# A change to a kernel

A Trainium2 kernel in raw Bass. Each change is traced through the code before it is run; then its result is given, and at the end why.

## The inputs

The reference program's inputs, by name, type and shape:

~~~text
x: float32 [2, 2048, 512]
ctx_768: float32 [2, 128, 384]
g_xattn: float32 [2]
g_ffn: float32 [2]
L0_xattn_Wq: float32 [512, 512]
L0_xattn_bq: float32 [512]
L0_xattn_Wkv: float32 [1024, 384]
L0_xattn_bkv: float32 [1024]
L0_xattn_Wo: float32 [512, 512]
L0_xattn_bo: float32 [512]
L0_ffn_w_router: float32 [512]
L0_ffn_W_qkv: float32 [1536, 512]
L0_ffn_W_out: float32 [512, 512]
L0_ffn_g1: float32 [512]
L0_ffn_g2: float32 [512]
L0_ffn_W1: float32 [1365, 512]
L0_ffn_W2: float32 [1365, 512]
L0_ffn_W3: float32 [512, 1365]
L1_xattn_Wq: float32 [512, 1024]
L1_xattn_Wk: float32 [384, 1024]
L1_xattn_Wv: float32 [384, 1024]
L1_xattn_Wo: float32 [1024, 512]
L1_xattn_bo: float32 [512]
L1_ffn_w1: float32 [2048, 512]
L1_ffn_conv_w: float32 [2048, 1, 3]
L1_ffn_conv_b: float32 [2048]
L1_ffn_w2: float32 [512, 2048]
~~~

## The kernel

This version passes the check below. Parts that the changes do not touch are left out, as marked.

~~~python
from contextlib import ExitStack, contextmanager
import numpy as np
import concourse.bass as bass
from concourse import mybir
ALU = mybir.AluOpType
ACT = mybir.ActivationFunctionType
AX = mybir.AxisListType
F32 = mybir.dt.float32
F32R = mybir.dt.float32r
BF16 = mybir.dt.bfloat16
I8 = mybir.dt.int8
I32 = mybir.dt.int32
P = 128
NB = 2
S = 2048
D = 512
KD = D // P
# ... lines 18 to 21 left out
TILE = 512
SUB = TILE // P
LAPS = S // TILE
STEPS = NB * LAPS
HG = 4
GROUPS = H // HG
CAP = 256
# ... lines 29 to 33 left out
MC = DH2 // P
# ... lines 35 to 42 left out
    def sem(name):
        handles.append(nc.alloc_semaphore(name=prefix + name))
        return handles[-1]
# ... lines 46 to 48 left out
def need(eng, sem, value):
    if not (isinstance(value, int) and value <= 0):
        eng.wait_ge(sem, value)
def wait_apart(eng, sem, value, passed):
    eng.wait_ge(sem, value)
    eng.sem_inc(passed, 1)
def run_steps(eng, step, ahead, front=1):
    for s in range(front):
        step(s // 2, s % 2)
    pairs = (STEPS - front - ahead) // 2
    with eng.Fori(0, pairs) as i:
        if front == 1:
            step(i, 1)
            step(i + 1, 0)
        else:
            step(i + 1, 0)
            step(i + 1, 1)
    for s in range(front + 2 * pairs, STEPS):
        step(s // 2, s % 2)
def is_last(lap, par, n):
    return isinstance(lap, int) and 2 * lap + par >= STEPS - n
def tile_view(x):
    return x.rearrange("(b n c p) d -> b n p c d", b=NB, c=SUB, p=P)
def constants(nc, ctx, io):
    c = {}
    def sb(name, shape, dt):
        c[name] = ctx.enter_context(nc.sbuf_tensor(name, shape, dt))
        return c[name]
    ident, identb = sb("ident", [P, P], F32), sb("identb", [P, P], BF16)
    ones = sb("ones", [P, P], F32)
    pick = sb("pick", [P, HG, P], BF16)
    half = sb("minus_half", [P, SUB], F32)
    graw, gates = sb("gates_raw", [P, 4], F32), sb("gates", [P, 4], F32)
    made, loaded = ctx.enter_context(nc.semaphore("const_made")), ctx.enter_context(nc.semaphore("gates_loaded"))
# ... lines 83 to 111 left out
    sb = lambda n, s, d: ctx.enter_context(nc.sbuf_tensor(L["name"] + n, s, d))
# ... lines 113 to 116 left out
        sb = lambda n, s: ctx.enter_context(nc.sbuf_tensor(L["name"] + n, s, F32))
        inner, MT = L["inner"], L["inner"] // P
        self.io, self.L, self.ps = io, L, ps
# ... lines 120 to 130 left out
        io, L = self.io, self.L
# ... lines 132 to 181 left out
def attention(nc, io, cst, L, context=None):
    dh, inner = L["dh"], L["inner"]
    QT = inner // P
# ... lines 185 to 187 left out
    scale = float(dh) ** -0.5
    tg = cst["gates"][:, L["gate"]:L["gate"] + 1]
    with stage_semaphores(nc, name) as sem, ExitStack() as ctx:
        sb = lambda n, s, d=F32: ctx.enter_context(nc.sbuf_tensor(name + n, s, d))
# ... lines 192 to 194 left out
        X = sb("x", [P, SUB, D])
        R = [sb(f"res{i}", [P, SUB, D]) for i in range(2)]
        xt = [sb(f"xT{i}", [P, KD, P]) for i in range(2)]
        xh, xl = sb("xT_high", [P, KD, TILE], F32R), sb("xT_low", [P, KD, TILE], F32R)
# ... lines 199 to 218 left out
            am = sb("amax", [P, SUB])
# ... lines 220 to 228 left out
        TX = ctx.enter_context(nc.psum_tensor(name + "TX", [P, KD, P], F32))
# ... lines 230 to 234 left out
        sp_passed, dve_passed = sem("sp_passed"), sem("dve_passed")
        x_in, r_in = sem("x_in"), [sem(f"r_in{i}") for i in range(2)]
        wq_hi, wq_lo = sem("wq_high"), sem("wq_low")
        stored = [sem(f"stored{i}") for i in range(2)]
        wo_ok, bo_ok, m2z = sem("wo_scaled"), sem("bo_scaled"), sem("m2_zeroed")
        ln_st, ln_mv, ln_var, ln_rs, ln_x = (sem(n) for n in ("ln_stats", "ln_mv", "ln_var", "ln_rstd", "ln_x"))
        x_tr, x_te, x_hi, x_lo = sem("x_transposed"), sem("xT_kept"), sem("xT_high"), sem("xT_low")
# ... lines 242 to 245 left out
        z_mm, pv, z_r, o_ok = sem("z_made"), sem("pv_made"), sem("rz_ready"), sem("oT_ready")
# ... lines 247 to 251 left out
        x_dr, out_dr = tile_view(io[L["x"]]), tile_view(io[L["out"]])
# ... lines 253 to 288 left out
            def store(lap, par):
                n = 2 * lap + par
                wait_apart(sp, p_done, SUB * (n + 1), sp_passed)
                sp.dma_start(out_dr[par, lap], R[par][:, :, :]).then_inc(stored[par], 16)
                if post == "route":
                    sp.dma_start(tile_view(io["xn2_d"])[par, lap], N2[par][:, :, :]).then_inc(stored[par], 16)
                    sp.dma_start(io["scores_d"].rearrange("(b n c p) -> b n p c", b=NB, c=SUB, p=P)[par, lap],
                                 rt[par][:, :], allow_slow_non_contiguous=True).then_inc(stored[par], 16)
                else:
                    sp.dma_start(padded_tile_view(io["xq_d"])[par, lap], N2[par][:, :, :]).then_inc(stored[par], 16)
                    sp.dma_start(io["rs_d"][:, 1:S + 1].rearrange("b (n c p) -> b n p c", c=SUB, p=P)[par, lap],
                                 rt[par][:, :], allow_slow_non_contiguous=True).then_inc(stored[par], 16)
            def step(lap, par):
                n = 2 * lap + par
                wait_apart(sp, stored[par], 48 * (lap + 1), sp_passed)
                sp.dma_start(R[par][:, :, :], x_dr[par, lap]).then_inc(r_in[par], 16)
                if not is_last(lap, par, 3):
                    wait_apart(sp, x_tr, SUB * (n + 3), sp_passed)
                    load_x(lap + 1 + par, par ^ 1)
                if not (isinstance(lap, int) and n == 0):
                    store(lap - 1 + par, par ^ 1)
# ... lines 310 to 341 left out
            def step(lap, par):
                n = 2 * lap + par
                first = isinstance(lap, int) and n == 0
                for c in range(SUB):
                    if c == 1 and not is_last(lap, par, 2):
                        ln_rstd(n + 2)
                    if c == SUB - 1 and not is_last(lap, par, 2):
                        for i in range(SUB - 1):
                            low_x(n + 2, i)
                    if not first:
                        post_rstd(n - 1, c)
                    if c == SUB - 1 and not is_last(lap, par, 2):
                        low_x(n + 2, SUB - 1)
                    if c < 2:
                        if c == 0:
                            pool.wait_ge(r_in[par], 16 * (lap + 1))
                        for i in (2 * c, 2 * c + 1):
                            pool.tensor_tensor(R[par][:, i, :], R[par][:, i, :], bo[:, :], ALU.add)\
                                .then_inc(biased, 1)
# ... lines 361 to 365 left out
            def keep_xT(n, c):
                act.wait_ge(x_tr, SUB * n + c + 1)
                need(act, x_lo, SUB * n + c - 1)
                act.activation(xt[c % 2][:, :, :], TX[:, :, :], ACT.Copy).then_inc(x_te, 1)
                act.wait_ge(x_te, SUB * n + c + 1)
                if c == 0:
                    need(act, q_mm, QT * n)
                act.activation(xh[:, :, c * P:(c + 1) * P], xt[c % 2][:, :, :], ACT.Copy).then_inc(x_hi, 1)
# ... lines 374 to 446 left out
            def project_out(n, par, c, part, parts):
                if part == 0:
                    pe.wait_ge(o_ok, QT * (n + 1))
                for k in range(part * QT // parts, (part + 1) * QT // parts):
                    mm = pe.matmul(PJ[:, :], oT[par][:, k, c * P:(c + 1) * P], wo[:, k, :],
                                   start=k == 0, stop=k == QT - 1)
                if part == parts - 1:
                    mm.then_inc(w_mm, 1)
# ... lines 455 to 552 left out
        def _(dve):
# ... lines 554 to 567 left out
            def add_out(n, lap, par, c):
                dve.wait_ge(w_mm, SUB * n + c + 1)
                dve.wait_ge(biased, SUB * n + c + 1)
                dve.tensor_tensor(R[par][:, c, :], PJ[:, :], R[par][:, c, :], ALU.add).then_inc(fin, 1)
                dve.wait_ge(fin, SUB * n + c + 1)
                dve.bn_stats(st2[:, c, :], R[par][:, c, :]).then_inc(p_st, 1)
                wait_apart(dve, p_st, SUB * n + c + 1, dve_passed)
                dve.bn_aggr(mv2[:, c, :], st2[:, c, :]).then_inc(p_mv, 1)
                dve.wait_ge(p_mv, SUB * n + c + 1)
                dve.tensor_scalar(var2[:, c:c + 1], mv2[:, c, 1:2], LN_EPS, None, ALU.add).then_inc(p_var, 1)
# ... lines 578 to 589 left out
            def quantise(n, lap, par, c):
                k = SUB * n + c + 1
                dve.wait_ge(p_rs, k)
                if c == 0:
                    dve.wait_ge(stored[par], 48 * (lap + 1))
                dve.tensor_scalar(xn[:, :], R[par][:, c, :], mv2[:, c, 0:1], rstd2[:, c:c + 1],
                                  ALU.subtract, ALU.mult).then_inc(p_xn, 1)
                dve.wait_ge(p_xn, k)
                dve.tensor_reduce(am[:, c:c + 1], xn[:, :], AX.X, ALU.max, apply_absolute_value=True)\
                   .then_inc(p_am, 1)
                dve.wait_ge(p_am, k)
                dve.tensor_scalar(rt[par][:, c:c + 1], am[:, c:c + 1], 1e-5, 1.0 / 127, ALU.max, ALU.mult)\
                   .then_inc(p_ra, 1)
                dve.wait_ge(p_ra, 2 * k - 1)
                dve.reciprocal(ra[:, c:c + 1], rt[par][:, c:c + 1]).then_inc(p_ra, 1)
                dve.wait_ge(p_ra, 2 * k)
                dve.tensor_scalar(N8[:, :], xn[:, :], ra[:, c:c + 1], None, ALU.mult).then_inc(p_i8, 1)
                dve.wait_ge(p_i8, k)
                dve.tensor_copy(N2[par][:, c, :], N8[:, :]).then_inc(p_done, 1)
# ... lines 609 to 650 left out
            def step(lap, par):
                n = 2 * lap + par
                first = isinstance(lap, int) and n == 0
# ... lines 654 to 707 left out
WH = WP // 2
WW = DH2 * D // P // WH
def weight_buffers(nc, ctx, sem, mean):
    sb = lambda n, s, d=F32: ctx.enter_context(nc.sbuf_tensor("W_" + n, s, d))
# ... lines 712 to 737 left out
    dve.tensor_scalar(wb["mean"][:, :], wb["sums"][:, :], 1.0 / (DH2 * D), 1e-5, ALU.mult, ALU.max)\
# ... lines 739 to 741 left out
def round_piece(act, wb, i):
    act.wait_ge(wb["loaded"][i % 2], 16 * (WH + i // 2 + 1))
    act.activation(wb["raw"][i % 2][:, :], wb["raw"][i % 2][:, :], ACT.Identity, bias=wb["magic"][:, :],
                   scale=wb["inv"][:, i // WH:i // WH + 1]).then_inc(wb["rounded"], 1)
# ... lines 746 to 757 left out
def choose_tokens(nc, io, cst, idx, xs, base, prefetch, context):
    NC = S // P
    ON_ACT = 6
    with stage_semaphores(nc, "B_") as sem, ExitStack() as ctx:
        sb = lambda n, s, d=F32: ctx.enter_context(nc.sbuf_tensor("B_" + n, s, d))
# ... lines 763 to 766 left out
        before, places = sb("before", [P, P]), sb("places", [P, CAP])
# ... lines 768 to 772 left out
        loaded, rows, turned, cols = sem("consts"), sem("rows"), sem("turned"), sem("cols")
# ... lines 774 to 778 left out
        with nc.Block() as block:
# ... lines 780 to 847 left out
            def _(act):
                def compare(b):
                    for i, c in enumerate(range(NC - ON_ACT, NC)):
                        n = b * NC + c
                        for side, (cols_, scale, bias, sign) in enumerate((
# ... lines 853 to 855 left out
                            act.activation(ahead[:, cols_], s_row[:, b, cols_], ACT.Relu, bias=bias[:, n:n + 1],
                                           scale=scale).then_inc(relus, 1)
# ... lines 858 to 860 left out
                        done = b * ON_ACT + i
# ... lines 862 to 880 left out
def choice_layer(nc, io, cst, context, mean):
    NS = NB * HALVES
    HD = D // H
    QT = D // P
    scale = float(HD) ** -0.5
    tgf = cst["gates"][:, 2:3]
    with stage_semaphores(nc, "C_") as sem, ExitStack() as ctx:
        sb = lambda n, s, d=F32: ctx.enter_context(nc.sbuf_tensor("C_" + n, s, d))
# ... lines 889 to 906 left out
        ss, rs = sb("ss", [P, NS]), sb("rs", [P, NS])
# ... lines 908 to 929 left out
        stat, ve, sc, out, turned, kept = (sem("1" + n) for n in ("stat", "var", "rstd", "normed", "turned", "hT"))
# ... lines 931 to 979 left out
        units = [(b, j) for b in range(NB) for j in range(QT)]
# ... lines 981 to 986 left out
        kz_h, kz_l, m_mm, m_mx, m_hi, m_lo, m_tr, m_te, s_mm, s_ex, pv, z_r, o_ok, m2z = (sem("2" + n) for n in names)
# ... lines 988 to 991 left out
        with nc.Block() as block:
# ... lines 993 to 999 left out
            def _(pe):
                identb = cst["identb"]
# ... lines 1002 to 1017 left out
                for n, (b, j) in enumerate(units):
                    k = (kzh[n % 2], kzl[n % 2])
                    toks = slice(b * CAP, (b + 1) * CAP)
# ... lines 1021 to 1079 left out
            def _(dve):
                def maxima(n):
# ... lines 1082 to 1084 left out
                    dve.tensor_reduce(mx[:, 1, :], PS[:, MB + 1:MB + 3, :].rearrange("p i (g x) -> p (i g) x", x=CAP),
                                      AX.X, ALU.max).then_inc(m_mx, 1)
# ... lines 1087 to 1095 left out
                for n, (b, j) in enumerate(units):
# ... lines 1097 to 1101 left out
                    dve.tensor_tensor(oT[:, j, b * CAP:(b + 1) * CAP], OB, rz[:, :], ALU.mult).then_inc(o_ok, 1)
# ... lines 1103 to 1105 left out
        stat, ve, sc, out, turned, kept = (sem("3" + n) for n in ("stat", "var", "rstd", "normed", "turned", "hT"))
        with nc.Block() as block:
# ... lines 1108 to 1116 left out
            def _(pe):
                pe.matmul(PS[:, 0, 0:WP], cst["ones"][:, :], wb["tot"][:, :], start=True, stop=True)\
                  .then_inc(wb["spread"], 1)
# ... lines 1120 to 1126 left out
            def _(dve):
                weight_means(dve, wb, PS[:, 0, 0:WP])
                for n in range(NS):
                    dve.wait_ge(made, n + 1)
                    dve.tensor_tensor(xs[:, n, :], PS[:, 4 + n, :], xs[:, n, :], ALU.add).then_inc(added, 1)
                    dve.scalar_tensor_tensor(out=base[:, n, :], in0=PS[:, 4 + n, :], scalar=tgf, in1=base[:, n, :],
                                             op0=ALU.mult, op1=ALU.add).then_inc(based, 1)
# ... lines 1134 to 1140 left out
            def _(act):
                for k in range(KD):
                    act.wait_ge(turned, k + 1)
                    act.activation(hT[:, k, :], PS[:, k, :], ACT.Copy).then_inc(kept, 1)
        made1, made2, silu, gated, made3, summed, put = (sem("4" + n) for n in (
            "gate_made", "up_made", "silu", "gated", "down_made", "summed", "scattered"))
        with ExitStack() as c4:
            sg = c4.enter_context(nc.sbuf_tensor("C_silu", [P, 2, SEL], F32))
            with nc.Block() as block:
                @block.sync
                def _(sp):
# ... lines 1152 to 1155 left out
                    for i in range(2):
                        sp.wait_ge(wb["stored"][i], 16 * WP // 2)
                @block.tensor
                def _(pe):
                    for m in range(MF):
# ... lines 1161 to 1163 left out
                        for wt, z, done in ((w1, 0, made1), (w2, 2, made2)):
# ... lines 1165 to 1167 left out
                            mm.then_inc(done, 1)
# ... lines 1169 to 1177 left out
                def _(act):
                    for m in range(MF):
# ... lines 1180 to 1183 left out
                        act.activation(sg[0:w, m % 2, :], PS[0:w, m % 2, :], ACT.Silu).then_inc(silu, 1)
# ... lines 1185 to 1187 left out
                def _(dve):
                    for m in range(MF):
                        w = min(P, DFF - m * P)
                        dve.wait_ge(silu, m + 1)
                        dve.wait_ge(made2, m + 1)
                        dve.tensor_tensor(gT[0:w, m, :], PS[0:w, 2 + m % 2, :], sg[0:w, m % 2, :], ALU.mult)\
# ... lines 1194 to 1196 left out
                    for n in range(NS):
                        dve.wait_ge(made3, n + 1)
                        dve.scalar_tensor_tensor(out=base[:, n, :], in0=PS[:, 4 + n, :], scalar=tgf, in1=base[:, n, :],
                                                 op0=ALU.mult, op1=ALU.add).then_inc(summed, 1)
# ... lines 1201 to 1205 left out
                                                base[:, n, :], None).then_inc(put, 16)
                    pool.wait_ge(put, 16 * NS)
def shape_constants():
    i = np.arange(P)
    tok = np.zeros((P, NB * S // P, 2), np.float32)
    tok[:, :, 0], tok[:, :, 1] = np.arange(NB * S // P)[None, :], i[:, None]
    masks = np.zeros((P, 2, P), np.float32)
    masks[:, 0, :] = np.where(i[None, :] > i[:, None], MASKED, 0.0)
    masks[:, 1, :] = masks[:, 0, :].T
    return {"c_before": (i[None, :] < i[:, None]).astype(np.float32), "c_tok": tok, "c_masks": masks,
            "c_places": np.arange(CAP, dtype=np.float32)[None, :]}
def padded_tile_view(x):
    return x[:, 1:S + 1, :].rearrange("b (n c p) d -> b n p c d", c=SUB, p=P)
def ternary_layer(nc, io, cst, mean):
# ... lines 1220 to 1534 stand in the diff
        cst = constants(nc, ctx, io)
        attention(nc, io, cst, LAYER0)
        mean = ctx.enter_context(nc.sbuf_tensor("w_mean", [P, 2], F32))
        with ExitStack() as kept:
            context = context_tensors(nc, kept, LAYER1)
            choice_layer(nc, io, cst, context, mean)
            attention(nc, io, cst, LAYER1, context)
        ternary_layer(nc, io, cst, mean)
def kernel(**inputs):
    import concourse.bacc as _bacc
    from concourse.bass_utils import run_bass_kernel_spmd as _run
    nc = _bacc.Bacc("TRN2", target_bir_lowering=False, num_devices=1)
    arrays, io = {}, {}
# ... lines 1548 to 1550 left out
        io[name] = nc.dram_tensor(f"in_{name}", a.shape, mybir.dt.from_np(a.dtype), kind="ExternalInput").ap()
    for name, shape, dt in (("x1_d", [NB * S, D], F32), ("xn2_d", [NB * S, D], F32), ("scores_d", [NB * S], F32),
                            ("x3_d", [NB * S, D], F32), ("xq_d", [NB, S + 2, D], BF16), ("rs_d", [NB, S + 2], F32),
                            ("w1b_d", [P, KD * DH2], BF16), ("w2b_d", [P, MC * D], BF16)):
        io[name] = nc.dram_tensor(name, shape, dt, kind="Internal").ap()
    io["out"] = nc.dram_tensor("out_0", [NB * S, D], F32, kind="ExternalOutput").ap()
# ... lines 1557 to 1559 left out
~~~

## The check

Each version is built for the chip and then run in the instruction-level simulator with its race detector on. The run must end, and the outputs must be finite and agree with the reference within bounds. A version can fail by a data race, a semaphore race, a deadlock, NaN or inf, wrong values, a read of memory that it has not written, or a refusal by the build. The simulator fills memory that was never written with NaN and refuses most reads of bytes that still belong to an earlier tile. The race detector takes semaphore waits and drains, with what follows from them, as order. Queue order serves between TensorE's matmuls and transposes, except in the row-tile case below; on another engine it does not order a compute instruction's write after an earlier compute instruction's read, whatever the distance. It also counts as data races, when nothing orders them, two engines on one PSUM bank and 32-partition quadrant, reads included; two matmuls from different row tiles of one tiling mode into one bank and quadrant; and two Pool instructions in which different Q7 cores both read or both write the same 16 partitions, the cores being counted from each operand's start partition. A wait on an engine's compute instruction covers its earlier compute instructions. Most reads of SBUF or PSUM bytes last written under another tensor's name are refused, padding included.

## Change 1, to the kernel above

~~~diff
--- before.py
+++ after.py
@@ -1220,315 +1220,310 @@
     tg = cst["gates"][:, 3:4]
     with stage_semaphores(nc, "E_") as sem, ExitStack() as ctx:
         sb = lambda n, s, d=F32: ctx.enter_context(nc.sbuf_tensor("E_" + n, s, d))
+        MP, NBUF, LAG, FOLD = MC // 2, 4, 2, 4
         w1q, w2q = sb("w1q", [P, KD, DH2], BF16), sb("w2q", [P, MC, D], BF16)
         cw, cb = sb("cw", [P, MC, 3]), sb("cb", [P, MC])
-        XQ, HQ = [sb(f"xq{i}", [P, SUB, D], BF16) for i in range(2)], [sb(f"hq{i}", [2, D], BF16) for i in range(2)]
-        XT = [sb(f"xT{i}", [P, KD, TILE + 2], BF16) for i in range(2)]
-        RS = [sb(f"rs{i}", [P, TILE + 2]) for i in range(2)]
+        XQ = [sb(f"xq{i}", [P, SUB, D], BF16) for i in range(2)]
+        XT = [sb(f"xT{i}", [P, KD, TILE], BF16) for i in range(2)]
+        RS = [sb(f"rs{i}", [P, TILE]) for i in range(2)]
         R = [sb(f"res{i}", [P, SUB, D]) for i in range(2)]
-        NBUF = 4
-        LAG = 2
-        LP = [sb(f"left{i}", [P, TILE]) for i in range(2)]
-        hh = [sb(f"hh{i}", [P, MC, 2]) for i in range(2)]
-        hs, cv = [sb(f"hs{i}", [P, TILE + 2]) for i in range(NBUF)], [sb(f"cv{i}", [P, TILE]) for i in range(NBUF)]
+        HQ, XH = sb("hq", [2 * STEPS, D], BF16), sb("xh", [P, KD, 2 * STEPS], BF16)
+        rsq, rsh, hh = sb("rs_q", [2 * STEPS, 1]), sb("rs_halo", [P, 2 * STEPS]), sb("hh", [P, MC, 2 * STEPS])
+        hs = [sb(f"hs{i}", [P, 2, TILE + 2]) for i in range(NBUF)]
+        U = [sb(f"centre{i}", [P, 2, TILE]) for i in range(2)]
         Y = [sb(f"y{i}", [P, MC, TILE]) for i in range(2)]
         y8, yb = sb("y8", [P, MC, TILE], I8), sb("yb", [P, MC, TILE], BF16)
-        am, a2, un, ru, f2 = sb("am", [P, TILE]), sb("a2", [P, SUB]), sb("unit", [P, SUB]), sb("ru", [P, SUB]), sb("f2", [P, SUB])
+        am = sb("am", [P, SUB, MP])
+        a2, un, ru = sb("a2", [P, SUB]), sb("unit", [P, SUB]), sb("ru", [P, SUB])
+        f2 = [sb(f"f2_{i}", [P, SUB]) for i in range(2)]
         pb = lambda n, s, d=F32: ctx.enter_context(nc.psum_tensor("E_" + n, s, d))
-        HP, TX = pb("HP", [P, 2, TILE]), pb("TX", [P, KD, TILE], BF16)
-        AM, SBK, OP = pb("AM", [P, TILE]), pb("SB", [P, TILE]), pb("OP", [P, 2, TILE])
-        hb = AM[:, 0:2 * MC].rearrange("p (m t) -> p m t", t=2)
-        ht = AM[:, 0:KD].bitcast(BF16).rearrange("p (k t) -> p k t", t=2)
+        HP, YT = pb("HP", [P, 2, 2, TILE]), pb("YT", [P, SUB, 2, P])
+        SBK, OP = pb("SB", [P, TILE]), pb("OP", [P, TILE])
+        TX = SBK[:, :].bitcast(BF16).rearrange("p (k n) -> p k n", n=TILE)
+        hb = YT[:, 0:2, :, :].rearrange("p c e x -> p (c e x)")[:, 0:MC * 2 * STEPS].rearrange("p (m t) -> p m t", t=2 * STEPS)
+        ht = YT[:, 2, 0, 0:KD * STEPS].bitcast(BF16).rearrange("p (k t) -> p k t", t=2 * STEPS)
+        hr = YT[:, 3, 0, 0:2 * STEPS]
         w1_in, w2_in, conv_in, cw_ok = sem("w1_in"), sem("w2_in"), sem("conv_in"), sem("taps_scaled")
-        sp_passed, pool_passed = sem("sp_passed"), sem("pool_passed")
         xq_in, rs_in, r_in, stored = ([sem(f"{n}{i}") for i in range(2)] for n in ("xq_in", "rs_in", "r_in", "stored"))
-        x_tr, x_te, h_tr = sem("x_transposed"), sem("xT_ready"), sem("h_transposed")
-        hb_mm, hh_ok, h_mm, h_s, h_halo = sem("halo_made"), sem("halo_kept"), sem("h_made"), sem("h_scaled"), sem("h_edges")
-        cen, t0, t2, sil = sem("centre"), sem("tap_left"), sem("tap_right"), sem("silu")
-        left_even, left_odd = sem("left_even"), sem("left_odd")
-        amx, am_tr, a2_ok, un_ok, ru_ok, f_ok = (sem(n) for n in ("amax", "amax_turned", "token_max", "unit_ok", "ru_ok", "f_ok"))
+        hq_in, h_tr, xh_ok, hb_mm, hh_ok = sem("hq_in"), sem("h_turned"), sem("xh_ready"), sem("halo_made"), sem("halo_kept")
+        x_tr, x_te = sem("x_transposed"), sem("xT_ready")
+        h_mm, h_s, h_halo = sem("h_made"), sem("h_scaled"), sem("h_edges")
+        tl, ce, co, t0, t2, sil = (sem(n) for n in ("tap_left", "centre_even", "centre_odd", "taps_added", "tap_right", "silu"))
+        y_tr, amk, a2_ok, un_ok, ru_ok, f_ok = (sem(n) for n in (
+            "y_turned", "amax_pair", "token_max", "unit_ok", "ru_ok", "f_ok"))
         sp_mm, q8, qb, o_mm, o_ok = sem("ru_spread"), sem("y_int8"), sem("y_bf16"), sem("out_made"), sem("out_added")
-        AT = dict(biggest=3, turn_max=5, units=4, spread=6, quant=(6, 7, 8, 9), out=(9, 11, 13, 15), add=(10, 12, 14),
-                  turn=3, edges=7, halo=8)
+        QUANT, CAST, OUT, ADD = (4, 5, 6, 7), (5, 6, 7, 0), (7, 1, 3, 5), (6, 0, 2, 4)
         r_dr, out_dr = tile_view(io["x3_d"]), tile_view(io["out"])
         xq_dr = padded_tile_view(io["xq_d"])
-        left = io["xq_d"][:, 0:S, :].rearrange("b (n r) d -> b n r d", r=TILE)
-        right = io["xq_d"][:, 2:S + 2, :].rearrange("b (n r) d -> b n r d", r=TILE)
-        rs_l = io["rs_d"][:, 0:S].rearrange("b (n a r) -> b n a r", a=1, r=TILE)
-        rs_r = io["rs_d"][:, 2:S + 2].rearrange("b (n a r) -> b n a r", a=1, r=TILE)
+        left = io["xq_d"][:, 0:S, :].rearrange("b (n r) d -> b n r d", r=TILE)[:, :, 0, :]
+        right = io["xq_d"][:, 2:S + 2, :].rearrange("b (n r) d -> b n r d", r=TILE)[:, :, TILE - 1, :]
+        rs_c = io["rs_d"][:, 1:S + 1].rearrange("b (n a r) -> b n a r", a=1, r=TILE)
+        rs_l = io["rs_d"][:, 0:S].rearrange("b (n r) -> b n r", r=TILE)[:, :, 0:1]
+        rs_r = io["rs_d"][:, 2:S + 2].rearrange("b (n r) -> b n r", r=TILE)[:, :, TILE - 1:TILE]
         block = ctx.enter_context(nc.Block())
         @block.sync
         def _(sp):
-            def load_rows(lap, par):
-                sp.dma_start(XQ[par][:, :, :], xq_dr[par, lap]).then_inc(xq_in[par], 16)
-                sp.dma_start(HQ[par][0:1, :], left[par, lap, 0:1]).then_inc(xq_in[par], 16)
-                sp.dma_start(HQ[par][1:2, :], right[par, lap, TILE - 1:TILE]).then_inc(xq_in[par], 16)
-            def load_units(lap, par):
-                sp.dma_start(RS[par][:, 0:TILE], rs_l[par, lap].to_broadcast([P, TILE])).then_inc(rs_in[par], 16)
-                sp.dma_start(RS[par][:, TILE:TILE + 2], rs_r[par, lap, :, TILE - 2:TILE].to_broadcast([P, 2]))\
-                  .then_inc(rs_in[par], 16)
-            def step(lap, par):
-                n = 2 * lap + par
-                if not is_last(lap, par, 1):
-                    if not (isinstance(lap, int) and n == 0):
-                        wait_apart(sp, h_s, MC * n, sp_passed)
-                    load_units(lap + par, par ^ 1)
-                if not is_last(lap, par, 2):
-                    wait_apart(sp, h_tr, n + 1, sp_passed)
-                    load_rows(lap + 1, par)
-                wait_apart(sp, stored[par], 16 * (lap + 1), sp_passed)
-                sp.dma_start(R[par][:, :, :], r_dr[par, lap]).then_inc(r_in[par], 16)
-                if not (isinstance(lap, int) and n == 0):
-                    store(lap - 1 + par, par ^ 1)
-            def store(lap, par):
-                wait_apart(sp, o_ok, SUB * (2 * lap + par + 1), sp_passed)
-                sp.dma_start(out_dr[par, lap], R[par][:, :, :]).then_inc(stored[par], 16)
-            for par in range(2):
-                sp.sem_inc(stored[par], 16)
-            load_rows(0, 0)
-            load_units(0, 0)
+            def load_rows(n):
+                sp.dma_start(XQ[n % 2][:, :, :], xq_dr[n % 2, n // 2]).then_inc(xq_in[n % 2], 16)
+            def load_units(n):
+                sp.dma_start(RS[n % 2][:, :], rs_c[n % 2, n // 2].to_broadcast([P, TILE])).then_inc(rs_in[n % 2], 16)
+            def store(n):
+                if n < STEPS - 1:
+                    sp.wait_ge(o_ok, SUB * (n + 1))
+                    sp.dma_start(out_dr[n % 2, n // 2], R[n % 2][:, :, :]).then_inc(stored[n % 2], 16)
+                else:
+                    for c in range(SUB):
+                        sp.wait_ge(o_ok, SUB * n + c + 1)
+                        sp.dma_start(out_dr[n % 2, n // 2, :, c], R[n % 2][:, c, :]).then_inc(stored[n % 2], 16)
+            load_rows(0)
+            for b in range(NB):
+                for at, x, r in ((b * LAPS, left, rs_l), (STEPS + b * LAPS, right, rs_r)):
+                    sp.dma_start(HQ[at:at + LAPS, :], x[b]).then_inc(hq_in, 16)
+                    sp.dma_start(rsq[at:at + LAPS, :], r[b], allow_slow_non_contiguous=True).then_inc(hq_in, 16)
+            load_units(0)
             sp.dma_start(w1q[:, :, :], io["w1b_d"].rearrange("p (k n) -> p k n", k=KD)).then_inc(w1_in, 16)
             sp.dma_start(cw[:, :, :], io["conv_w"]).then_inc(conv_in, 16)
             sp.dma_start(cb[:, :], io["conv_b"]).then_inc(conv_in, 16)
+            load_rows(1)
+            load_units(1)
             sp.dma_start(w2q[:, :, :], io["w2b_d"].rearrange("p (k n) -> p k n", k=MC)).then_inc(w2_in, 16)
-            load_rows(0, 1)
-            run_steps(sp, step, 1, front=2)
-            store(LAPS - 1, 1)
-            for par in range(2):
-                sp.wait_ge(stored[par], 16 * (LAPS + 1))
+            for n in range(2):
+                sp.dma_start(R[n][:, :, :], r_dr[n, 0]).then_inc(r_in[n], 16)
+            for n in range(2, STEPS + 1):
+                if n < STEPS:
+                    sp.wait_ge(x_tr, 2 * (n - 1))
+                    load_rows(n)
+                    sp.wait_ge(h_s, MP * (n - 1))
+                    load_units(n)
+                if n > 2:
+                    r = n - 1
+                    store(r - 2)
+                    sp.wait_ge(stored[r % 2], 16 * (r // 2))
+                    sp.dma_start(R[r % 2][:, :, :], r_dr[r % 2, r // 2]).then_inc(r_in[r % 2], 16)
+            for n in (STEPS - 2, STEPS - 1):
+                store(n)
+            sp.wait_ge(stored[0], 16 * LAPS)
+            sp.wait_ge(stored[1], 16 * (LAPS - 1 + SUB))
         @block.tensor
         def _(pe):
             identb, ident = cst["identb"], cst["ident"]
-            def turn(n, lap, par):
-                need(pe, a2_ok, n - 2)
-                need(pe, hh_ok, n)
-                pe.wait_ge(xq_in[par], 48 * (lap + 1))
-                for k in range(KD):
+            def turn(n, half):
+                need(pe, x_te, 2 * n + half)
+                need(pe, q8, SUB * (n - 2))
+                pe.wait_ge(xq_in[n % 2], 16 * (n // 2 + 1))
+                for i, k in enumerate((2 * half, 2 * half + 1)):
                     for c in range(SUB):
-                        mm = pe.transpose(TX[:, k, c * P:(c + 1) * P], XQ[par][:, c, k * P:(k + 1) * P], identb[:, :])
+                        mm = pe.transpose(TX[:, i, c * P:(c + 1) * P], XQ[n % 2][:, c, k * P:(k + 1) * P], identb[:, :])
                 mm.then_inc(x_tr, 1)
-                for k in range(KD):
-                    mm = pe.transpose(ht[:, k, :], HQ[par][:, k * P:(k + 1) * P], identb[0:2, 0:2])
-                mm.then_inc(h_tr, 1)
-            def edges(n, par):
-                pe.wait_ge(x_te, 2 * n + 2)
-                need(pe, a2_ok, n - 1)
+            def edges():
+                pe.wait_ge(xh_ok, 1)
                 for m in range(MC):
                     for k in range(KD):
-                        mm = pe.matmul(hb[:, m, :], w1q[:, k, m * P:(m + 1) * P], XT[par][:, k, TILE:TILE + 2],
+                        mm = pe.matmul(hb[:, m, :], w1q[:, k, m * P:(m + 1) * P], XH[:, k, :],
                                        start=k == 0, stop=k == KD - 1)
                 mm.then_inc(hb_mm, 1)
-            def project_out(n, c, half):
-                if half == 0:
-                    pe.wait_ge(qb, SUB * n + c + 1)
-                    need(pe, o_ok, SUB * n + c - 1)
-                for k in range(half * MC // 2, (half + 1) * MC // 2):
-                    mm = pe.matmul(OP[:, c % 2, :], yb[:, k, c * P:(c + 1) * P], w2q[:, k, :], start=k == 0, stop=k == MC - 1)
-                if half:
-                    mm.then_inc(o_mm, 1)
-            def turn_max(n, turned):
-                pe.wait_ge(amx, n + 1)
-                pe.wait_ge(x_te, 2 * turned)
+            def project_in(n, p):
+                i = MP * n + p
+                if p == 0:
+                    pe.wait_ge(x_te, 2 * n + 2)
+                need(pe, h_s, i - 1)
+                for e in range(2):
+                    m = 2 * p + e
+                    for k in range(KD):
+                        mm = pe.matmul(HP[:, i % 2, e, :], w1q[:, k, m * P:(m + 1) * P], XT[n % 2][:, k, :],
+                                       start=k == 0, stop=k == KD - 1)
+                mm.then_inc(h_mm, 1)
+            def project_out(n, c):
+                pe.wait_ge(qb, SUB * n + c + 1)
+                need(pe, o_ok, SUB * n + c)
+                for k in range(MC):
+                    mm = pe.matmul(OP[:, :], yb[:, k, c * P:(c + 1) * P], w2q[:, k, :], start=k == 0, stop=k == MC - 1)
+                mm.then_inc(o_mm, 1)
+            def turn_y(i):
+                pe.wait_ge(sil, i + 1)
+                need(pe, amk, i)
                 for c in range(SUB):
-                    mm = pe.transpose(AM[:, c * P:(c + 1) * P], am[:, c * P:(c + 1) * P], ident[:, :])
-                mm.then_inc(am_tr, 1)
+                    for e in range(2):
+                        mm = pe.transpose(YT[:, c, e, :], Y[i // MP % 2][:, 2 * (i % MP) + e, c * P:(c + 1) * P], ident[:, :])
+                mm.then_inc(y_tr, 1)
             def spread(n):
                 pe.wait_ge(ru_ok, n + 1)
+                pe.wait_ge(x_te, 2 * min(n + 3, STEPS))
                 need(pe, q8, SUB * n)
                 for c in range(SUB):
                     mm = pe.transpose(SBK[:, c * P:(c + 1) * P], ru[:, c:c + 1].to_broadcast([P, P]), ident[:, :])
                 mm.then_inc(sp_mm, 1)
-            turn(0, 0, 0)
+            for half in range(2):
+                turn(0, half)
+            pe.wait_ge(hq_in, 16 * 4 * NB)
+            for k in range(KD):
+                mm = pe.transpose(ht[:, k, :], HQ[:, k * P:(k + 1) * P], identb[0:2 * STEPS, 0:2 * STEPS])
+            pe.transpose(hr, rsq[:, 0:1].to_broadcast([2 * STEPS, P]), ident[0:2 * STEPS, 0:2 * STEPS]).then_inc(h_tr, 1)
             pe.wait_ge(w1_in, 16)
-            edges(0, 0)
-            pe.wait_ge(w2_in, 16)
-            def step(lap, par):
-                n = 2 * lap + par
-                first = isinstance(lap, int) and n == 0
-                for m in range(MC):
-                    if m == AT["edges"] and not is_last(lap, par, 1):
-                        edges(n + 1, par ^ 1)
-                    if not first and m == AT["turn_max"]:
-                        turn_max(n - 1, STEPS if is_last(lap, par, 1) else n + 2)
-                    if not first and m == AT["spread"]:
+            for n in range(STEPS + 2):
+                for p in range(MP):
+                    i = MP * n + p
+                    if n < STEPS:
+                        project_in(n, p)
+                    if i == 0:
+                        edges()
+                        pe.wait_ge(w2_in, 16)
+                    if i == 1:
+                        pe.wait_ge(hh_ok, 1)
+                    if 0 <= i - FOLD - 1 < MP * STEPS:
+                        turn_y(i - FOLD - 1)
+                    if n + 1 < STEPS and p in (1, 3):
+                        turn(n + 1, p // 2)
+                    if 1 <= n <= STEPS and p == FOLD + 1:
                         spread(n - 1)
-                    if m == AT["turn"] and not is_last(lap, par, 1):
-                        turn(n + 1, lap + par, par ^ 1)
-                    for c, at in enumerate(AT["out"]):
-                        if not first and m in (at, at + 1):
-                            project_out(n - 1, c, m - at)
-                    need(pe, h_s, MC * n + m - 1)
-                    for k in range(KD):
-                        mm = pe.matmul(HP[:, m % 2, :], w1q[:, k, m * P:(m + 1) * P], XT[par][:, k, 0:TILE],
-                                       start=k == 0, stop=k == KD - 1)
-                    mm.then_inc(h_mm, 1)
-                if not first:
-                    project_out(n - 1, SUB - 1, 1)
-            run_steps(pe, step, 1, front=2)
-            turn_max(STEPS - 1, STEPS)
-            spread(STEPS - 1)
-            for c in range(SUB):
-                for half in range(2):
-                    project_out(STEPS - 1, c, half)
+                    if p in OUT:
+                        done = n - 1 if p == MP - 1 else n - 2
+                        if 0 <= done < STEPS:
+                            project_out(done, OUT.index(p))
         @block.gpsimd
         def _(pool):
-            def edge(n, par, m):
-                need(pool, t2, MC * n + m - NBUF + 1)
-                pool.tensor_tensor(hs[m % NBUF][:, 0:TILE + 2:TILE + 1], hh[par][:, m, :], cst["ones"][:, 0:2],
-                                   ALU.mult).then_inc(h_halo, 1)
-            def left_tap(n, m):
-                i = MC * n + m
-                if m % 2 == 0:
+            def halo(n, p):
+                i, t = MP * n + p, n % 2 * LAPS + n // 2
+                need(pool, t2, 2 * (i - NBUF + 1))
+                pool.tensor_tensor(hs[i % NBUF][:, :, 0:TILE + 2:TILE + 1], hh[:, 2 * p:2 * p + 2, t:2 * STEPS:STEPS],
+                                   cst["ones"][:, 0:4].rearrange("p (a t) -> p a t", a=2), ALU.mult).then_inc(h_halo, 1)
+            pool.wait_ge(cw_ok, 1)
+            pool.wait_ge(hh_ok, 1)
+            halo(0, 0)
+            for n in range(STEPS):
+                for p in range(MP):
+                    i = MP * n + p
                     pool.wait_ge(h_s, i + 1)
-                    if not (isinstance(i, int) and i < 2):
-                        pool.wait_ge(t0, i - 1)
-                    wait_apart(pool, h_halo, i + 1, pool_passed)
-                    pool.tensor_scalar(LP[0][:, :], hs[m % NBUF][:, 0:TILE], cw[:, m, 0:1], None, ALU.mult)\
-                        .then_inc(left_even, 1)
-                    pool.wait_ge(left_even, MC // 2 * n + m // 2 + 1)
-                else:
-                    pool.wait_ge(left_odd, MC // 2 * n + m // 2 + 1)
-                pool.wait_ge(cen, i + 1)
-                pool.tensor_tensor(cv[m % NBUF][:, :], cv[m % NBUF][:, :], LP[m % 2][:, :], ALU.add).then_inc(t0, 1)
-            def step(lap, par):
-                n = 2 * lap + par
-                pool.wait_ge(hh_ok, n + 1)
-                edge(n, par, 0)
-                for m in range(MC):
-                    if m + 1 < MC:
-                        edge(n, par, m + 1)
-                    left_tap(n, m)
-            pool.wait_ge(cw_ok, 1)
-            run_steps(pool, step, 1, front=2)
+                    need(pool, t0, i - 1)
+                    pool.tensor_tensor(U[i % 2][:, 0, :], hs[i % NBUF][:, 0, 1:TILE + 1],
+                                       cw[:, 2 * p, 1:2].to_broadcast([P, TILE]), ALU.mult).then_inc(ce, 1)
+                    if i + 1 < MP * STEPS:
+                        halo((i + 1) // MP, (i + 1) % MP)
+                    pool.wait_ge(tl, 2 * (i + 1))
+                    pool.wait_ge(co, i + 1)
+                    pool.wait_ge(ce, i + 1)
+                    y = Y[n % 2][:, 2 * p:2 * p + 2, :]
+                    pool.tensor_tensor(y, y, U[i % 2][:, :, :], ALU.add).then_inc(t0, 1)
         @block.scalar
         def _(act):
-            def keep_xT(n, par):
-                act.wait_ge(x_tr, n + 1)
-                act.activation(XT[par][:, :, 0:TILE], TX[:, :, :], ACT.Copy).then_inc(x_te, 1)
-                act.wait_ge(h_tr, n + 1)
-                act.activation(XT[par][:, :, TILE:TILE + 2], ht, ACT.Copy).then_inc(x_te, 1)
+            def keep_xT(n, half):
+                act.wait_ge(x_tr, 2 * n + half + 1)
+                act.activation(XT[n % 2][:, 2 * half:2 * half + 2, :], TX[:, :, :], ACT.Copy).then_inc(x_te, 1)
             def to_bf16(n, c):
                 act.wait_ge(q8, SUB * n + c + 1)
                 need(act, o_mm, SUB * (n - 1) + c + 1)
                 toks = slice(c * P, (c + 1) * P)
                 act.activation(yb[:, :, toks], y8[:, :, toks], ACT.Copy).then_inc(qb, 1)
-            def silu(n, par, m):
-                act.wait_ge(t2, MC * n + m + 1)
-                if m == 0:
+            def products(n, p):
+                i = MP * n + p
+                act.wait_ge(h_s, i + 1)
+                need(act, t0, i - 1)
+                act.activation(U[i % 2][:, 1, :], hs[i % NBUF][:, 1, 1:TILE + 1], ACT.Copy,
+                               scale=cw[:, 2 * p + 1, 1:2]).then_inc(co, 1)
+                act.wait_ge(h_halo, i + 1)
+                if p == 0:
                     need(act, q8, SUB * (n - 1))
-                act.activation(Y[par][:, m, :], cv[m % NBUF][:, :], ACT.Silu).then_inc(sil, 1)
-            keep_xT(0, 0)
+                for e in range(2):
+                    m = 2 * p + e
+                    act.activation(Y[n % 2][:, m, :], hs[i % NBUF][:, e, 0:TILE], ACT.Identity,
+                                   bias=cb[:, m:m + 1], scale=cw[:, m, 0:1]).then_inc(tl, 1)
+            def silu(i):
+                act.wait_ge(t2, 2 * i + 2)
+                y = Y[i // MP % 2][:, 2 * (i % MP):2 * (i % MP) + 2, :]
+                act.activation(y, y, ACT.Silu).then_inc(sil, 1)
+            for half in range(2):
+                keep_xT(0, half)
+            act.wait_ge(h_tr, 1)
+            act.activation(XH[:, :, :], ht, ACT.Copy).then_inc(xh_ok, 1)
+            act.activation(rsh[:, :], hr, ACT.Copy).then_inc(xh_ok, 1)
             act.wait_ge(cw_ok, 1)
             act.wait_ge(conv_in, 32)
-            def step(lap, par):
-                n = 2 * lap + par
-                first = isinstance(lap, int) and n == 0
-                for m in range(MC):
-                    i = MC * n + m
-                    act.wait_ge(h_s, i + 1)
-                    need(act, sil, i - NBUF + 1)
-                    act.activation(cv[m % NBUF][:, :], hs[m % NBUF][:, 1:TILE + 1], ACT.Identity,
-                                   bias=cb[:, m:m + 1], scale=cw[:, m, 1:2]).then_inc(cen, 1)
-                    if m % 2:
-                        act.wait_ge(h_halo, i + 1)
-                        need(act, t0, i - 1)
-                        act.activation(LP[1][:, :], hs[m % NBUF][:, 0:TILE], ACT.Copy, scale=cw[:, m, 0:1])\
-                           .then_inc(left_odd, 1)
-                    if m >= LAG:
-                        silu(n, par, m - LAG)
-                    elif not first:
-                        silu(n - 1, par ^ 1, m - LAG + MC)
-                    if not first and m in AT["quant"]:
-                        to_bf16(n - 1, AT["quant"].index(m))
-                    if m == AT["turn"] - 1 and not is_last(lap, par, 1):
-                        keep_xT(n + 1, par ^ 1)
-            run_steps(act, step, 1, front=2)
-            for m in range(MC - LAG, MC):
-                silu(STEPS - 1, 1, m)
-            for c in range(SUB):
-                to_bf16(STEPS - 1, c)
+            for n in range(STEPS + 2):
+                for p in range(MP):
+                    i = MP * n + p
+                    if n < STEPS:
+                        products(n, p)
+                    if 0 <= i - LAG < MP * STEPS:
+                        silu(i - LAG)
+                    if p in CAST:
+                        s = n - 1 if p else n - 2
+                        if 0 <= s < STEPS:
+                            to_bf16(s, CAST.index(p))
+                    if n + 1 < STEPS and p in (2, 4):
+                        keep_xT(n + 1, p // 2 - 1)
         @block.vector
         def _(dve):
-            def halo(n, lap, par):
-                dve.wait_ge(hb_mm, n + 1)
-                dve.wait_ge(rs_in[par], 32 * (lap + 1))
-                need(dve, h_halo, MC * (n - 1))
-                dve.tensor_tensor(hh[par][:, :, :], hb, RS[par][:, 0:TILE + 2:TILE + 1].rearrange("p (a t) -> p a t", a=1)
-                                  .to_broadcast([P, MC, 2]), ALU.mult).then_inc(hh_ok, 1)
-            def right_tap(n, m):
-                b = m % NBUF
-                dve.wait_ge(t0, MC * n + m + 1)
-                dve.scalar_tensor_tensor(out=cv[b][:, :], in0=hs[b][:, 2:TILE + 2], scalar=cw[:, m, 2:3],
-                                         in1=cv[b][:, :], op0=ALU.mult, op1=ALU.add).then_inc(t2, 1)
-            def biggest(n, par):
-                dve.wait_ge(sil, MC * (n + 1))
-                need(dve, am_tr, n)
-                dve.tensor_reduce(am[:, :], Y[par][:, :, :].rearrange("p m t -> p t m"), AX.X, ALU.max,
-                                  apply_absolute_value=True).then_inc(amx, 1)
+            def scale(n, p):
+                i = MP * n + p
+                dve.wait_ge(h_mm, i + 1)
+                if p == 0:
+                    dve.wait_ge(rs_in[n % 2], 16 * (n // 2 + 1))
+                need(dve, t2, 2 * (i - NBUF + 1))
+                dve.tensor_tensor(hs[i % NBUF][:, :, 1:TILE + 1], HP[:, i % 2, :, :],
+                                  RS[n % 2][:, :].rearrange("p (a t) -> p a t", a=1).to_broadcast([P, 2, TILE]),
+                                  ALU.mult).then_inc(h_s, 1)
+            def right_taps(i):
+                n, p = divmod(i, MP)
+                dve.wait_ge(t0, i + 1)
+                for e in range(2):
+                    m = 2 * p + e
+                    dve.scalar_tensor_tensor(out=Y[n % 2][:, m, :], in0=hs[i % NBUF][:, e, 2:TILE + 2],
+                                             scalar=cw[:, m, 2:3], in1=Y[n % 2][:, m, :], op0=ALU.mult, op1=ALU.add)\
+                       .then_inc(t2, 1)
+            def biggest(i):
+                dve.wait_ge(y_tr, i + 1)
+                if i % MP == 0:
+                    need(dve, a2_ok, i // MP)
+                dve.tensor_reduce(am[:, :, i % MP], YT[:, :, :, :].rearrange("p c e x -> p c (e x)"), AX.X, ALU.max,
+                                  apply_absolute_value=True).then_inc(amk, 1)
             def units(n):
-                dve.wait_ge(am_tr, n + 1)
-                dve.tensor_reduce(a2[:, :], AM[:, :].rearrange("p (c x) -> p c x", c=SUB), AX.X, ALU.max)\
-                   .then_inc(a2_ok, 1)
+                dve.wait_ge(amk, MP * (n + 1))
+                dve.tensor_reduce(a2[:, :], am[:, :, :], AX.X, ALU.max).then_inc(a2_ok, 1)
                 dve.wait_ge(a2_ok, n + 1)
                 dve.tensor_scalar(un[:, :], a2[:, :], 1e-5, 1.0 / 127, ALU.max, ALU.mult).then_inc(un_ok, 1)
                 dve.wait_ge(un_ok, n + 1)
                 need(dve, sp_mm, n)
                 dve.reciprocal(ru[:, :], un[:, :]).then_inc(ru_ok, 1)
-                dve.tensor_scalar(f2[:, :], un[:, :], mean[:, 1:2], tg, ALU.mult, ALU.mult).then_inc(f_ok, 1)
-            def quantise(n, par, c):
+                need(dve, o_ok, SUB * (n - 1))
+                dve.tensor_scalar(f2[n % 2][:, :], un[:, :], mean[:, 1:2], tg, ALU.mult, ALU.mult).then_inc(f_ok, 1)
+            def quantise(n, c):
                 dve.wait_ge(sp_mm, n + 1)
                 need(dve, qb, SUB * (n - 1) + c + 1)
                 toks = slice(c * P, (c + 1) * P)
-                dve.tensor_tensor(y8[:, :, toks], Y[par][:, :, toks],
+                dve.tensor_tensor(y8[:, :, toks], Y[n % 2][:, :, toks],
                                   SBK[:, toks].rearrange("p (a t) -> p a t", a=1).to_broadcast([P, MC, P]),
                                   ALU.mult).then_inc(q8, 1)
-            def add_out(n, lap, par, c):
+            def add_out(n, c):
                 dve.wait_ge(o_mm, SUB * n + c + 1)
-                dve.wait_ge(r_in[par], 16 * (lap + 1))
-                dve.scalar_tensor_tensor(out=R[par][:, c, :], in0=OP[:, c % 2, :], scalar=f2[:, c:c + 1], in1=R[par][:, c, :],
-                                         op0=ALU.mult, op1=ALU.add).then_inc(o_ok, 1)
+                dve.wait_ge(r_in[n % 2], 16 * (n // 2 + 1))
+                dve.wait_ge(f_ok, n + 1)
+                dve.scalar_tensor_tensor(out=R[n % 2][:, c, :], in0=OP[:, :], scalar=f2[n % 2][:, c:c + 1],
+                                         in1=R[n % 2][:, c, :], op0=ALU.mult, op1=ALU.add).then_inc(o_ok, 1)
             dve.wait_ge(conv_in, 32)
             dve.tensor_scalar(cw[:, :, :], cw[:, :, :], mean[:, 0:1], None, ALU.mult).then_inc(cw_ok, 1)
             dve.wait_ge(cw_ok, 1)
-            halo(0, 0, 0)
-            def step(lap, par):
-                n = 2 * lap + par
-                first = isinstance(lap, int) and n == 0
-                for m in range(MC):
-                    if not first:
-                        if m == AT["biggest"]:
-                            biggest(n - 1, par ^ 1)
-                        if m == AT["quant"][0]:
-                            dve.wait_ge(f_ok, n)
-                        if m in AT["quant"]:
-                            quantise(n - 1, par ^ 1, AT["quant"].index(m))
-                    dve.wait_ge(h_mm, MC * n + m + 1)
-                    need(dve, t2, MC * n + m - NBUF + 1)
-                    dve.tensor_tensor(hs[m % NBUF][:, 1:TILE + 1], HP[:, m % 2, :], RS[par][:, 1:TILE + 1],
-                                      ALU.mult).then_inc(h_s, 1)
-                    if not first and m == AT["units"]:
-                        units(n - 1)
-                    if m >= LAG:
-                        right_tap(n, m - LAG)
-                    elif not first:
-                        right_tap(n - 1, m - LAG + MC)
-                    if m == 0 and not (isinstance(lap, int) and n < 2):
-                        add_out(n - 2, lap - 1, par, SUB - 1)
-                    if not first and m in AT["add"]:
-                        add_out(n - 1, lap - 1 + par, par ^ 1, AT["add"].index(m))
-                    if m == AT["halo"] and not is_last(lap, par, 1):
-                        halo(n + 1, lap + par, par ^ 1)
-            run_steps(dve, step, 1, front=2)
-            for m in range(MC - LAG, MC):
-                right_tap(STEPS - 1, m)
-            add_out(STEPS - 2, LAPS - 1, 0, SUB - 1)
-            biggest(STEPS - 1, 1)
-            units(STEPS - 1)
-            dve.wait_ge(f_ok, STEPS)
-            for c in range(SUB):
-                quantise(STEPS - 1, 1, c)
-            for c in range(SUB):
-                add_out(STEPS - 1, LAPS - 1, 1, c)
+            dve.wait_ge(hb_mm, 1)
+            dve.wait_ge(xh_ok, 2)
+            dve.tensor_tensor(hh[:, :, :], hb, rsh[:, :].rearrange("p (a t) -> p a t", a=1)
+                              .to_broadcast([P, MC, 2 * STEPS]), ALU.mult).then_inc(hh_ok, 1)
+            for n in range(STEPS + 2):
+                for p in range(MP):
+                    i = MP * n + p
+                    if 0 <= i - FOLD < MP * STEPS:
+                        biggest(i - FOLD)
+                    if n < STEPS:
+                        scale(n, p)
+                    if 0 <= i - LAG < MP * STEPS:
+                        right_taps(i - LAG)
+                    if 1 <= n <= STEPS:
+                        if p == FOLD - 1:
+                            units(n - 1)
+                        if p in QUANT:
+                            quantise(n - 1, QUANT.index(p))
+                    if p in ADD:
+                        done = n - 1 if p == ADD[0] else n - 2
+                        if 0 <= done < STEPS:
+                            add_out(done, ADD.index(p))
 _OUT_SHAPE = (NB, S, D)
 def program(nc, io):
     with ExitStack() as ctx:
~~~

### Trace

1. Hunks, in order.
 - Buffers: HQ, XH, rsq, rsh and hh become once-only halo storage for 16 edge rows. XT and RS lose their two edge columns. hs holds pairs of channel tiles, U replaces LP and cv, am becomes [P, SUB, MP], and f2 is doubled.
 - PSUM: HP, YT, SBK and OP. TX lies in SBK; hb, ht and hr lie in YT.
 - Semaphores are renamed and added (hq_in, xh_ok, tl, ce, co, y_tr, amk). sp_passed, pool_passed, cen, left_even and left_odd go.
 - DRAM views for halo rows and centre units are new.
 - - SP, PE, Pool, ACT and DVE programs are unrolled; PE, ACT and DVE run over `range(STEPS + 2)` with pairs p.

2. Space and shapes. The old indices reach 15 and QUANT ends at 7, so MC = 16 and MP = 8. HP takes 4 banks, YT 2, SBK 1, OP 1: eight, as before (2+2+1+1+2). hb uses 256 fp32 columns of YT's first bank. ht (32 words) and hr (16) lie in the second. TX is 2×512 bf16 = 2 KiB. SBUF is about 183 KiB plus a few KiB of constants against roughly 208 usable, some 3 KiB of growth.

3. Halo indices. `left` row 512n of the padded tensor is token 512n−1; `right` row 512n+511+2 is token 512n+512. Rows land at b*4+lap and 8+b*4+lap. Pool uses `t = n % 2 * LAPS + n // 2` and `t:2 * STEPS:STEPS`, i.e. t and t+8: left, then right. They go to hs columns 0 and 513 through `0:TILE + 2:TILE + 1`. Consistent. Eight DMAs raise hq_in to 128, and PE waits `16 * 4 * NB` = 128, the full total. Who writes the padding rows of xq_d and rs_d is left out; the old code read the same rows.

4. Start-up. PE: turn(0,0), turn(0,1) (needs x_te 1), ht and hr transposes, h_tr. ACT: two keep_xT, then XH and rsh, xh_ok 2. PE: project_in(0,0), edges after xh_ok 1, writing YT's first bank while ACT may still read hr in the second; the Trainium skill's PSUM page makes collisions a matter of bank and quadrant, so this is clear. DVE: hb_mm 1 and xh_ok 2, then hh. PE waits hh_ok at i = 1, before any turn_y (i = 5). No overwrite of hb, ht or hr can come early.

5. SBK shared by TX and spread. In iteration n, turn(n+1) runs at p = 1 and 3 with `need(pe, q8, SUB * (n - 2))`, which is 4(n−1): quantise through step n−2 has finished reading. spread(n−1) at p = 5 waits x_te 2·min(n+2, 8), so ACT has copied turn(n+1). ACT and DVE readings of that bank are thus separated through PE. turn half 1 also needs x_te of half 0. For n = 8 the wait is 16, and x_te ends at 16.

6. Does DVE waiting ahead of PE deadlock? biggest(j) sits at DVE index j+4 before scale(j+4), so h_s is j+4. Its producer turn_y(j) sits at PE index j+5 after project_in(j+5), which needs h_s ≥ (j+5)−1 = j+4. Exactly met. turn_y(j) also needs sil j+1 (right_taps(j) at DVE j+2, silu at ACT j+2) and amk j (DVE j+3). Closed.

7. Other forward waits.
 - DVE p = 4: quantise(n−1,0) waits spread at PE p = 5; that needs ru_ok (DVE p = 3) and x_te from ACT p = 4, whose silu needs right_taps done at DVE p = 4 before quantise. It proceeds.
 - DVE p = 6: add_out(n−1,0) waits PE p = 7, which needs h_s 8n+6, amk 8n+2 and qb from ACT p = 5, all available.
 - DVE p = 0, 2, 4: add_out(n−2, 1..3) wait PE p = 1, 3, 5. At p = 3, PE's turn(n+1,1) needs keep_xT at ACT p = 2, which needs right_taps at DVE p = 2, placed ahead of add_out.
 - project_out c = 3 at p = 5 needs to_bf16(n−2,3) at ACT p = 0. All forward.

8. Pool chain. Pool i does ce, then halo(i+1) needing t2 2(i−2), i.e. right_taps(i−3) at DVE i−1, then the add after tl 2(i+1), co and ce. ACT products(i) need h_halo i+1, given in Pool i−1. No cycle arises.

9. hs and U reuse. scale(i) needs t2 2(i−3): right_taps(i−4) complete, and that followed t0, which followed tl, co and ce, so all four readers are done. Column 0 is seen by ACT after h_halo; DVE gets column 513 through t0←tl←h_halo. U[i%2] is rewritten after t0 ≥ i−1, so the add of i−2 has read it.

10. Y reuse. At p = 0 ACT waits q8 4(n−1): quantise(n−2) complete. PE readings: turn_y(8(n−2)+7) precedes spread(n−2) in PE order, and sp_mm precedes q8. The sums are left tap plus bias, centre, right tap, then SiLU in place after `2 * i + 2`. quantise follows sil through y_tr, amk, ru_ok and sp_mm.

11. Same-engine hazards on DVE, where queue order is no cover. am: column 0 waits a2_ok. a2: un_ok was awaited. un: its f2 reader is covered by `dve.wait_ge(f_ok, n + 1)` in add_out(n,0), iteration n+1, p = 6, before units(n+1). ru waits sp_mm; f2[n%2] waits o_ok 4(n−1), the end of add_out(n−2). y8 waits qb, yb waits o_mm.

12. XT and XQ. keep_xT(n+1) overwrites XT last read by project_in(n−1), and x_tr comes from a later PE instruction. load_rows(n) waits x_tr 2(n−1), load_units(n) h_s 8(n−1): both the full step n−2.

13. SP and tail. R(r) loads after store(r−2) and stored 16·(r//2). r = 7: store(5), stored[1] 48. Final: stored[0] = 64; stored[1] = 48 + 4·16 = 112 = 16·(LAPS−1+SUB). Index n = 9 finishes project_out(7,1..3), to_bf16(7,3) and add_out(7,1..3). Every c of steps 0 to 7 occurs once, in order.

14. Operands. Pool touches SBUF only; each DVE instruction has one PSUM tensor input. bf16 transposes have even runs (128 and 16) on word starts. biggest sees tokens on partitions, reduces 256 channels per pair with absolute value, then units reduces the eight pairs: the per-token maximum. spread returns ru per token along the free axis, right for quantise.

15. Weighing. No fault found. The riskiest access is turn writing TX over SBK, closed by `need(pe, q8, SUB * (n - 2))` and spread's x_te wait; next is the exact h_s margin of step 6. The forecast is a pass, with remaining doubt on builder rules for the new views.

Verdict before the run: it passes the check (chance of passing: 85 in 100).

### Result

The version passed the check. It also gave the right result on a Trainium2 chip.

## Why change 1 passed

A near version deadlocked:

~~~text
DeadlockException: Deadlock detected!
simulate(): machine quiescent with 21 timeline(s) still parked — deadlock:
  Core 0: SP waits for DVE, DVE waits for PE, PE waits for SP.
  The program has branches, so an instruction said to be still to come may never run.
  Core 0: SP is stuck at I-11348 (DMACopy, kernel.py:1273): E_out_added (Sem141) is 1 and must be >= 4. DVE I-14872 (TensorScalarPtr, kernel.py:1497) would add 1, but comes 1 instruction after I-14871, where DVE is stuck; 30 more instructions would add to it.
  Core 0: DVE is stuck at I-14871 (EventSemaph
~~~

From that version to this one:

~~~diff
--- before.py
+++ after.py
@@ -1290,12 +1290,15 @@
             for n in range(2):
                 sp.dma_start(R[n][:, :, :], r_dr[n, 0]).then_inc(r_in[n], 16)
-            for n in range(2, STEPS):
-                sp.wait_ge(x_tr, 2 * (n - 1))
-                load_rows(n)
-                sp.wait_ge(h_s, MP * (n - 1))
-                load_units(n)
-                store(n - 2)
-                sp.wait_ge(stored[n % 2], 16 * (n // 2))
-                sp.dma_start(R[n % 2][:, :, :], r_dr[n % 2, n // 2]).then_inc(r_in[n % 2], 16)
+            for n in range(2, STEPS + 1):
+                if n < STEPS:
+                    sp.wait_ge(x_tr, 2 * (n - 1))
+                    load_rows(n)
+                    sp.wait_ge(h_s, MP * (n - 1))
+                    load_units(n)
+                if n > 2:
+                    r = n - 1
+                    store(r - 2)
+                    sp.wait_ge(stored[r % 2], 16 * (r // 2))
+                    sp.dma_start(R[r % 2][:, :, :], r_dr[r % 2, r // 2]).then_inc(r_in[r % 2], 16)
             for n in (STEPS - 2, STEPS - 1):
                 store(n)
~~~

It holds because SP issues the load of step 3's rows before it blocks on `store(0)`. PE at n = 2, p = 1 runs `turn(3, 0)` ahead of `project_out(0, 1)`, and that turn waits `pe.wait_ge(xq_in[n % 2], 16 * (n // 2 + 1))`, which is xq_in1 ≥ 32, raised only by `load_rows(3)`.

In the near version the n = 2 trip ran `store(n - 2)`, that is store(0), before its load of R. It needs E_out_added ≥ 4, while `load_rows(3)` came only in the next trip. Values 2 to 4 need `project_out(0, 1)` to `project_out(0, 3)`, queued on PE behind that turn. The message matches: E_out_added is 1, SP waits for DVE, DVE for PE, PE for SP. PE's exact wait is not printed; xq_in1 ≥ 32 is likely.

Here `if n > 2:` with `r = n - 1` puts store(0) in the n = 3 trip, after `load_rows(3)` and `load_units(3)`. Those two wait x_tr ≥ 4 and h_s ≥ 16: the first is reached within PE trip 0, the second at the end of DVE trip 1, which needs PE up to `turn_y(11)` at n = 2, p = 0, still ahead of `turn(3, 0)`. The extra trip n = 8 loads R for step 7. The deciding rule, from code and message: each engine passes its waits in queue order, so a load must not stand behind a store that depends on it.

The trace in hindsight. The forecast was right, but the tightest place was not closed. Step 13 covers only reuse and totals for SP; step 7 ends "All forward" for add_out(n−2, 1..3) after checking keep_xT, without the xq_in wait inside `turn(n+1, 0)` and the SP position of `load_rows(n+1)`. Those decide between this version and the near one.

Step 2 is false in "some 3 KiB of growth": the changed tensors go from 37,216 to 39,332 bytes per partition, a growth of 2,116 bytes, about 2.1 KiB. Step 14's "each DVE instruction has one PSUM tensor input" holds only as at most one: `right_taps` and `units` read SBUF alone. The other counts recompute correctly, including h_s j+4 in step 6 and stored totals 64 and 112.

Step 3 leaves the padding writer to left-out lines. The run settles that doubt and step 15's about builder rules for the new views.

To carry over. When loads and stores share one in-order DMA-issuing queue, and a store is moved or a consumer is delayed by a step, trace whether the work that satisfies the store's wait sits, on another engine, behind a wait for a load issued after that store.
